# A change to a kernel

A Trainium2 kernel in raw Bass. Each change is traced through the code before it is run; then its result is given, and at the end why.

## The inputs

The reference program's inputs, by name, type and shape:

~~~text
L0_attn_x: float32 [4, 512, 256]
L0_attn_W_K: float32 [16, 128, 256]
L0_attn_W_Q: float32 [16, 128, 256]
L0_attn_W_V: float32 [16, 128, 256]
L0_attn_W_O: float32 [256, 2048]
L0_ffn_down_w: float32 [256, 128]
L0_ffn_down_b: float32 [128]
L0_ffn_up_w: float32 [128, 256]
L0_ffn_up_b: float32 [256]
L0_ffn_router_w: float32 [256, 8]
L0_ffn_router_b: float32 [8]
L0_ffn_shared_w1: float32 [128, 128]
L0_ffn_shared_b1: float32 [128]
L0_ffn_shared_w2: float32 [128, 128]
L0_ffn_shared_b2: float32 [128]
L0_ffn_core_w: float32 [256, 256]
L0_ffn_core_b: float32 [256]
L0_ffn_e0_w1: float32 [128, 128]
L0_ffn_e0_b1: float32 [128]
L0_ffn_e0_w2: float32 [128, 128]
L0_ffn_e0_b2: float32 [128]
L0_ffn_e1_w1: float32 [128, 256]
L0_ffn_e1_b1: float32 [256]
L0_ffn_e1_w2: float32 [256, 128]
L0_ffn_e1_b2: float32 [128]
L0_ffn_e2_w1: float32 [128, 384]
L0_ffn_e2_b1: float32 [384]
L0_ffn_e2_w2: float32 [384, 128]
L0_ffn_e2_b2: float32 [128]
L0_ffn_e3_w1: float32 [128, 512]
L0_ffn_e3_b1: float32 [512]
L0_ffn_e3_w2: float32 [512, 128]
L0_ffn_e3_b2: float32 [128]
L0_ffn_e4_w1: float32 [128, 128]
L0_ffn_e4_b1: float32 [128]
L0_ffn_e4_w2: float32 [128, 128]
L0_ffn_e4_b2: float32 [128]
L0_ffn_e5_w1: float32 [128, 256]
L0_ffn_e5_b1: float32 [256]
L0_ffn_e5_w2: float32 [256, 128]
L0_ffn_e5_b2: float32 [128]
L0_ffn_e6_w1: float32 [128, 384]
L0_ffn_e6_b1: float32 [384]
L0_ffn_e6_w2: float32 [384, 128]
L0_ffn_e6_b2: float32 [128]
L0_ffn_e7_w1: float32 [128, 512]
L0_ffn_e7_b1: float32 [512]
L0_ffn_e7_w2: float32 [512, 128]
L0_ffn_e7_b2: float32 [128]
L0_c: float32 [4, 256]
L0_wmod: float32 [256, 1536]
~~~

## The kernel

This version passes the check below. Parts that the changes do not touch are left out, as marked.

~~~python
from contextlib import ExitStack
import concourse.bass as bass
from concourse import mybir
F32 = mybir.dt.float32
F32R = mybir.dt.float32r
U32 = mybir.dt.uint32
ALU = mybir.AluOpType
ACT = mybir.ActivationFunctionType
AX = mybir.AxisListType
B, S, D, H, DH = 4, 512, 256, 16, 128
NU = B * H
NG = 4
HID = [128, 256, 384, 512, 128, 256, 384, 512]
NC = sum(HID) // 128
ORDER = [3, 2, 0, 1, 4, 5, 6, 7]
PLACE = [n for n, e in enumerate(ORDER) for _ in range(HID[e] // 128)]
LAG = 4
FIRST_ACC = 6
EULER = 2.718281828459045
WARM = 60, 16, 12
INV = 1.0 / float(DH) ** 0.5
BIG = 3.0e38
F_W1, F_DOWN, F_CORE, F_SH1, F_SH2, F_UP, F_RT = 0, 2560, 2816, 3328, 3456, 3584, 3840
F_END = 3856
W2_END = NC * 128
C_ID, C_MASK, C_EXM, C_IOTA, C_COST, C_RB, C_ONE, C_END = 0, 128, 640, 800, 808, 816, 824, 832
B_DOWN, B_SH1, B_B1, B_SH2, B_END = 0, 1, 2, 22, 23
P_OFF = [0, 128, 384, 768]
S_AT = [(1, 0), (2, 256), (1, 128), (0, 0)]
S_ORDER = [(1, [0, 2]), (0, [3]), (2, [1])]
T_BLK = [(0, 4), (4, 3), (8, 2), (7, 1)]
def unit(u):
    return u // 16, (u % 16) // 4, u % 4
# ... lines 34 to 36 left out
    def put(where, i, *events):
        where.setdefault(i, []).extend(events)
# ... lines 39 to 68 left out
        for ev in events:
# ... lines 70 to 73 left out
        def add(*events):
            for ev in events:
                plan.append(ev)
                if steps and ev[0] in ("S", "q", "wo", "z", "v"):
                    plan.extend(steps.pop(0))
# ... lines 79 to 95 left out
    def put(t, j, *events):
        at.setdefault((t, j), []).extend(events)
    def router(b, steps, weights):
        first, exps, rest = steps
        put(*first, ("r", b))
        put(first[0], first[1] + 1, ("rs", b, 1), ("rs", b, 2))
        for c in range(4):
            put(exps[0], exps[1] + c, ("rp", b, c))
        for k, j in enumerate(rest[1], 3):
            put(rest[0], j, ("rs", b, k))
        put(*weights, ("wt", b))
# ... lines 107 to 166 left out
def EXP_OF(n):
    t, j = divmod(n, NC + 1)
    return t, (0 if j == 0 else 1 + PLACE[j - 1])
MISC = {"h": True, "q": True, "k": True, "v": True, "z": True, "wo": False, "h2": True, "r": False,
        "dn": True, "up": False, "wt": False, "D": False, "mg": False, "ms": False, "dt": False}
BY_V = (0, 1, 21, 22)
ACT_NM = ((0, 1), (1, 0), (1, 1), (6, 0), (6, 1), (7, 0), (7, 1))
NB_AT = {0: 1, 1: 2, 6: 3, 7: 4}
OWN = [("acc", B - 1, 8)]
def build(nc, x, ct, wmod, wat, wfa, wfb, cst, bcol, b2, ub, cb, out, scr, scw):
# ... lines 177 to 179 left out
    for n, ev in enumerate(plan):
        if ev[0] in MISC:
# ... lines 182 to 195 left out
    with ExitStack() as ctx:
        def sb(name, cols, dt=F32, parts=128):
            return ctx.enter_context(nc.sbuf_tensor(name, [parts, cols], dt))
        def sem(name):
            return ctx.enter_context(nc.semaphore(name))
        hh, hl = sb("hh", 4096, F32R), sb("hl", 4096, F32R)
        W = [sb("W0", 8192, F32R), sb("W1", 8192, F32R)]
        X = sb("X", 4096)
# ... lines 204 to 215 left out
        sm = sb("sm", 4)
        nb = sb("nb", 4)
        ri = sb("ri", 4)
        wg = sb("wg", 128)
        rt = sb("rt", 256)
        ebase = sb("ebase", 32)
        ru = sb("ru", 32, U32)
        g0 = sb("g0", 20 + 160)
        sb("spare", 8)
        Dz = sb("Dz", 128, mybir.dt.bfloat16)
        Dm = sb("Dm", 128, F32R, parts=96)
        g0z = sb("g0z", 320, F32R)
        with ExitStack() as att:
            def sa(name, cols, dt=F32):
                return att.enter_context(nc.sbuf_tensor(name, [128, cols], dt))
            qk = sa("qk", 2048, F32R)
            PB = sa("PB", 1280)
            pt0 = sa("pth0", 1280, F32R), sa("ptl0", 1280, F32R)
            vh, vl = sa("vh", 2048, F32R), sa("vl", 2048, F32R)
            pt1 = sa("pth1", 1280, F32R), sa("ptl1", 1280, F32R)
            pth, ptl = [pt0[0], pt1[0]], [pt0[1], pt1[1]]
            zt = sa("zt", 2048, F32R)
        ur = sb("ur", 2048, F32R)
        Gr = sb("Gr", 4096, F32R)
        G4h = sb("G4h", 512, F32R)
        gob = sb("gob", 256)
        ol, oh = sb("ol", 512, F32R), sb("oh", 512, F32R)
        wgw, G4l = sb("wgw", 512, F32R), sb("G4l", 512, F32R)
        prod = sb("prod", 1024)
        gxh, gxl = sb("gxh", 2048, F32R), sb("gxl", 2048, F32R)
        PS = [ctx.enter_context(nc.psum_tensor(f"S{n}", [128, 512], F32)) for n in range(3)]
        PT = [ctx.enter_context(nc.psum_tensor(f"T{n}", [128, 512], F32)) for n in range(2)]
        M = [ctx.enter_context(nc.psum_tensor(f"M{n}", [128, 512], F32)) for n in range(3)]
        HID_AT = PS + M[2:]
        ident = cc[:, C_ID:C_ID + 128]
        Yt = gab[:, 1024:2304]
        mask = cc[:, C_MASK:C_MASK + 512]
# ... lines 253 to 260 left out
        s_pt = [sem("s_pt0"), sem("s_pt1")]
        s_ph, s_pl, s_pv = sem("s_ph"), sem("s_pl"), sem("s_pv")
        s_v, s_a, s_mh = sem("s_v"), sem("s_a"), sem("s_mh")
        s_ve, s_r0, s_xn = sem("s_ve"), sem("s_r0"), sem("s_xn")
# ... lines 265 to 276 left out
        s_fin, s_out = sem("s_fin"), sem("s_out")
        def bank(ev):
            return (M + PT)[bank_no[ev]]
        def hi_done(eng, n):
            eng.wait_ge(s_w1, 1) if n == 1 else eng.wait_ge(s_wh, n + (n == 0))
        def lo_done(eng, n):
            if n in BY_V:
                eng.wait_ge(s_wd, 1 + BY_V.index(n))
            else:
                eng.wait_ge(s_wl, n - 1)
        def hT(b, k):
            s = slice(b * 1024 + k * 512, b * 1024 + k * 512 + 512)
            return hh[:, s], hl[:, s]
        def hTc(b, k, c):
            s = slice(b * 1024 + k * 512 + c * 128, b * 1024 + k * 512 + c * 128 + 128)
            return hh[:, s], hl[:, s]
        def wt(slot, at, n):
            return W[slot][:, at:at + n], W[slot][:, 4096 + at:4096 + at + n]
        def z_half(u, c2):
            e = u % 2
            return 2 * e + c2 if u // 2 % 2 == 0 else e + 2 * c2
        def zs(u):
            if u == NU - 2:
                both = ur[:, 1024:2048].rearrange("p (s a n) -> p s a n", s=2, a=2)
                return both[:, :, 0], both[:, :, 1]
            n, m = z_half(u, 0), z_half(u, 1)
            both = zt[:].rearrange("p (s a n) -> p s a n", s=4, a=2)[:, n:m + 1:m - n]
            return both[:, :, 0], both[:, :, 1]
        def zc(u, c2, c):
            if u == NU - 2:
                o = 1024 + c2 * 512 + 128 * c
                return ur[:, o:o + 128], ur[:, o + 256:o + 384]
            o = z_half(u, c2) * 512 + 128 * c
            return zt[:, o:o + 128], zt[:, o + 256:o + 384]
        def P_blocks(i, j0, n):
            a = P_OFF[i] + 128 * j0
            return PB[:, a:a + 128 * n].rearrange("p (j s c) -> p j c s", s=32, c=4)
        def Y_blocks(k, n):
            return Yt.rearrange("p (c k r) -> p k c r", c=4, k=10)[:, k:k + 3 * n - 2:3]
        def pt_block(t, j):
            k, n = T_BLK[j]
            return t[:].rearrange("p (b k r) -> p k b r", b=4, k=10)[:, k:k + n]
        def u_at(t):
            o = (t % 2) * 1024
            return ur[:, o:o + 512], ur[:, o + 512:o + 1024]
        def gx_at(t, k):
            o = (t % 2) * 1024 + k * 512
            return gxh[:, o:o + 512], gxl[:, o:o + 512]
        def acc_at(t):
            return stage[:, 1024 + (t % 2) * 512:1536 + (t % 2) * 512]
        def Gs(n):
            k = (n + 2) % 5
            if k == 4:
                return G4h[:], G4l[:]
            return Gr[:, k * 1024:k * 1024 + 512], Gr[:, k * 1024 + 512:k * 1024 + 1024]
        def wb_at(i):
            o = (i % 4 > 1) * 512
            return (gab if i % 4 in (0, 3) else tmp)[:, o:o + 512]
        def wT(t):
            return rows_r[0:96, (t % 2) * 512:512 + (t % 2) * 512]
        def wF(t):
            return fb[0:8, 0:512]
        def xn_at(ev):
            return stage[:, 0:1024] if ev[:2] in (("h2", 2), ("h2", 3)) else tmp[:]
        def lane(pair, a, n):
            return pair[0][:, a:a + n], pair[1][:, a:a + n]
        def piece(n):
            if n < 16:
                return wat[n // 4][:, (n % 4) * 1024:(n % 4) * 1024 + 1024], (n // 4) % 2, (n % 4) * 1024, 1024
            if n < 20:
                a = (n - 16) * 1024
                w = min(1024, F_END - a)
                return wfa[:, a:a + w], 0, a, w
            a = (n - 20) * 1024
            w = min(1024, W2_END - a)
            return wfb[:, a:a + w], 1, a, w
        def piece_after(n):
            if n < 8:
                return None
            if n < 20:
                return ("wo", 8 * (n // 4) - 9, 1)
            return (("q", NU - 1), ("k", NU - 1), ("v", NU // 2 - 1, 1))[n - 20]
        tmp_read = [use[("h", b, 1)] + 1 for b in range(B)] + [use[("h2", b, 1)] + 1 for b in range(B)]
        block = ctx.enter_context(nc.Block())
        @block.sync
        def _(sp):
            def load(n):
                src, _, _, w = piece(n)
                sp.dma_start(stage[:, (n % 2) * 1024:(n % 2) * 1024 + w], src).then_inc(s_st[n % 2], 16)
            def load_x(b):
                sp.dma_start(X[:, b * 1024:b * 1024 + 1024], x[:, b * 1024:b * 1024 + 1024]).then_inc(s_x[b], 16)
# ... lines 368 to 376 left out
            for ev in plan:
# ... lines 378 to 389 left out
                elif ev[0] == "wl":
                    i = ev[1]
                    sp.wait_ge(s_ws[i // 8], 16)
                    if i in (0, 3):
                        sp.wait_ge(me, use[("wo", NU // 2 - 5 + 4 * (i == 3), 1)] + 1)
                    elif i < 3:
                        sp.wait_ge(mf, use[("h2", 1, 1)] + 1)
# ... lines 397 to 400 left out
                elif ev[0] == "tr":
# ... lines 402 to 405 left out
                    for b in range(4):
                        src = Yt[32 * b:32 * b + 32, :].rearrange("p (c n) -> p c n", c=4)
                        sp.dma_start(ptl[u % 2][:, 320 * b:320 * b + 320].bitcast(F32), src).then_inc(s_pt[u % 2], 16)
                elif ev == ("z", NU - 1):
                    sp.wait_ge(s_gd, 32)
                    sp.wait_ge(s_pt[1], 64 * (NU // 2))
                    flat = scr[1].rearrange("(o b) n -> o (b n)", o=1)
                    sp.dma_start(gab[:, 1024:2048], flat.broadcast_to([128, 1024])).then_inc(s_gb, 16)
# ... lines 414 to 420 left out
        def _(pool):
# ... lines 422 to 430 left out
            for ev in plan:
                if ev[0] == "st" and ev[2] == 3:
                    if ln_no == 0:
                        pool.wait_ge(s_mh, 2)
# ... lines 435 to 437 left out
                if ev[0] == "mg":
                    rg, g1, g2 = fb[0:4, 0:512], gab[0:4, 0:512], gab[0:4, 512:1024]
                    pool.wait_ge(s_ob, 2)
                    pool.wait_ge(me, use[ev] + 1)
                    pool.tensor_scalar(g2, rg, 0.0, 0.5, ALU.is_ge, ALU.subtract).then_inc(s_gr, 1)
                    pool.wait_ge(s_gr, 1)
                    pool.tensor_tensor(g1, rg, g2, ALU.mult).then_inc(s_gr, 1)
# ... lines 445 to 451 left out
                if ev[0] == "mh":
                    pool.wait_ge(s_gd, 32)
                    flat = scr[0].rearrange("(o b) n -> o (b n)", o=1)
                    pool.dma_start(gab[:, 0:1024], flat.broadcast_to([128, 1024])).then_inc(s_g, 16)
                if ev[0] == "acc" and ev[2] > 0 and ev not in OWN:
                    _, t, e = ev
                    i = 8 * t + e - 1
                    pool.wait_ge(s_ac, acc_no[(t, e)] + 1)
                    pool.wait_ge(s_pa, i) if i else None
                    pool.tensor_tensor(acc_at(t), acc_at(t), prod[:, (i % 2) * 512:(i % 2) * 512 + 512],
                                       ALU.add).then_inc(s_pa, 1)
                if ev[0] == "rp" or ev[0] == "rs" and ev[2] == 9:
                    pool.wait_ge(s_rt, 15 * ev[1] + (3 if ev[0] == "rp" else 10))
                    if ev[0] == "rp":
                        w, dst, src = 8, rt[:, 64 + 8 * ev[2]:72 + 8 * ev[2]], rt[:, 32 + 8 * ev[2]:40 + 8 * ev[2]]
                    else:
                        w, dst, src = 4, rt[:, 168:172], rt[:, 160:164]
                    pool.tensor_tensor(dst, ebase[:, 0:w], src, ALU.pow).then_inc(s_le, 1)
                if ev == ("wh", 1):
                    _, slot, a, w = piece(1)
                    pool.wait_ge(s_st[1], 16)
                    pool.tensor_copy(wt(slot, a, w)[0], stage[:, 1024:2048]).then_inc(s_w1, 1)
                if ev[0] == "wh" and ev[1] not in BY_V:
                    n = ev[1]
                    _, slot, a, w = piece(n)
                    hi, lo = wt(slot, a, w)
                    hi_done(pool, n)
                    pool.tensor_tensor(lo, stage[:, (n % 2) * 1024:(n % 2) * 1024 + w], hi.bitcast(F32),
                                       ALU.subtract).then_inc(s_wl, 1)
                if ev[0] == "wx" or ev[0] == "wo" and ("wx",) + ev[1:] not in plan:
                    _, p, c2 = ev
                    a = unit(2 * p)[1] * 1024 + c2 * 512
                    pool.wait_ge(me, use[("wo", p, c2)] + 1)
                    if p:
                        pool.wait_ge(s_y, 2 * p + c2 - 1)
                    pool.tensor_tensor(X[:, a:a + 512], X[:, a:a + 512], fb[:, c2 * 512:c2 * 512 + 512],
                                       ALU.add).then_inc(s_y, 1)
                if ev[0] == "pt":
                    u = ev[1]
                    for c in range(0 if u == NU - 2 else 2):
                        s = slice(640 * c, 640 * c + 640)
                        pool.wait_ge(s_ph, 2 * u + c + 1)
                        pool.tensor_tensor(ptl[u % 2][:, s], ptl[u % 2][:, s].bitcast(F32),
                                           pth[u % 2][:, s].bitcast(F32), ALU.subtract).then_inc(s_pl, 1)
                if ev[0] == "hs":
                    _, t, k = ev
                    pool.wait_ge(me, use[("h2", t, 1)] + 1)
                    pool.wait_ge(mf, use[("h2", 3, 1)] + 1)
                    a, l = hT(t, k)
                    pool.wait_ge(s_xg, 2 * t + k)
                    pool.tensor_tensor(stage[:, 0:512], a.bitcast(F32), l.bitcast(F32), ALU.add).then_inc(s_hs, 1)
                if ev[0] == "xb":
                    t = ev[1]
                    g = gab[:, 1024 + t * 256:1280 + t * 256]
                    if t:
                        pool.wait_ge(s_xb, 2 * t)
                    pool.wait_ge(s_xn, 2 * (B + t) + 2)
                    pool.wait_ge(s_gb, 16)
                    pool.tensor_tensor(gob[:], oub[:], g, ALU.mult).then_inc(s_xb, 1)
                    pool.wait_ge(s_xb, 2 * t + 1)
                    y = X[:, t * 1024:t * 1024 + 1024].rearrange("p (a n) -> p a n", a=4)
                    gg = gob[:].rearrange("p (a n) -> p a n", a=1)
                    pool.tensor_tensor(y, y, gg.broadcast_to([128, 4, 256]), ALU.add).then_inc(s_xb, 1)
                if ev[0] == "up" and ev[1] < B - 1:
                    _, t, c = ev
                    y = X[:, t * 1024 + c * 512:t * 1024 + c * 512 + 512]
# ... lines 518 to 521 left out
        def _(act):
            act.dma_start(sil[:, 0:8], ct).then_inc(s_ct, 16)
            def exps(u, ns):
                for n in ns:
                    bk, chunks = S_ORDER[n]
                    act.wait_ge(s_M, 3 * u + n + 1)
                    if u > 0 and n == 0:
                        act.wait_ge(s_ty, u)
                    for i in chunks:
                        w = 128 * (i + 1)
                        a = S_AT[i][1]
                        ins = act.activation(PB[:, P_OFF[i]:P_OFF[i] + w], PS[bk][:, a:a + w], ACT.Exp,
                                             bias=nb[:, i:i + 1], scale=-1.0, accum_out=sm[:, i:i + 1])
                    ins.then_inc(s_E, 1)
            for ev in plan:
# ... lines 537 to 540 left out
                elif kind == "b1":
                    act.wait_ge(s_bc, 16)
                    act.activation(g0[:, 0:20], bc[:, B_B1:B_B1 + 20], ACT.Gelu).then_inc(s_g0, 1)
                elif kind == "wh" and ev[1] != 1:
                    n = ev[1]
                    _, slot, a, w = piece(n)
                    act.wait_ge(s_st[n % 2], 16 * (n // 2 + 1))
                    if piece_after(n):
                        act.wait_ge(mf, use[piece_after(n)] + 1)
                    act.copy(wt(slot, a, w)[0], stage[:, (n % 2) * 1024:(n % 2) * 1024 + w]).then_inc(s_wh, 1)
                elif kind == "nm" and ev[1:] in ACT_NM:
                    _, n, k = ev
                    b = n % B
                    dst = stage if n >= 6 else tmp
                    act.wait_ge(s_nb, NB_AT[n])
                    if n == 6:
                        act.wait_ge(s_wd, 1 + BY_V.index(22))
                    elif n and k == 0:
                        act.wait_ge(mf, tmp_read[n - 1])
                    for c in (2 * k, 2 * k + 1):
                        s = slice(b * 1024 + 256 * c, b * 1024 + 256 * c + 256)
                        ins = act.activation(dst[:, 256 * c:256 * c + 256], X[:, s], ACT.Identity,
                                             bias=rs[:, 8 + c:9 + c], scale=rs[:, 4 + c:5 + c])
                    ins.then_inc(s_xn, 1)
                elif kind in ("h", "h2"):
# ... lines 566 to 569 left out
                        act.wait_ge(s_mc, 1)
                    bias = modt[:, o + 4 * k + b:o + 4 * k + b + 1]
                    scale = modt[:, o + 8 + 4 * k + b:o + 9 + 4 * k + b]
                    act.activation(hT(b, k)[0], bank(ev)[:], ACT.Identity, bias=bias, scale=scale).then_inc(mh, 1)
                    act.activation(bank(ev)[:], bank(ev)[:], ACT.Identity, bias=bias, scale=scale).then_inc(s_v, 1)
                elif kind == "norm":
                    u = ev[1]
                    act.wait_ge(s_ri, u + 1)
                    for i in (1, 0, 2, 3):
                        p = PB[:, P_OFF[i]:P_OFF[i] + 128 * (i + 1)]
                        act.activation(p, p, ACT.Copy, scale=ri[:, i:i + 1]).then_inc(s_P3, 1)
                elif kind in ("q", "k", "v", "z"):
                    act.wait_ge(mf, use[ev] + 1)
                    if kind == "q":
                        dst = qk[:, 0:512]
                    elif kind == "k":
                        dst = qk[:, 1024:1536]
                    elif kind == "v":
                        o = (ev[1] % 2) * 1024 + ev[2] * 512
                        dst = vh[:, o:o + 512]
                    else:
                        dst = zs(ev[1])[0]
                    src = bank(ev)[:].rearrange("p (s n) -> p s n", s=2) if kind == "z" else bank(ev)[:]
                    act.copy(dst, src).then_inc(mh, 1)
                    if kind == "q" and ev[1] >= 2:
                        exps(ev[1] - 1, [1, 2])
                elif kind == "ex" or kind == "S" and ev[1] < NU - 1:
                    u = ev[1]
                    exps(u, [0] if 1 <= u < NU - 1 else [0, 1, 2])
                elif kind == "ra":
                    act.wait_ge(s_rt, 3)
                    act.activation(rt[:, 64:96], rt[:, 32:64], ACT.Exp).then_inc(s_ra, 1)
                elif kind == "pt":
                    u = ev[1]
                    act.wait_ge(s_pt[u % 2], 64 * (u // 2 + 1))
                    for c in range(2):
                        s = slice(640 * c, 640 * c + 640)
                        act.copy(pth[u % 2][:, s], ptl[u % 2][:, s].bitcast(F32)).then_inc(s_ph, 1)
                elif kind == "dn":
                    t = ev[1]
                    act.wait_ge(mf, use[ev] + 1)
                    if t:
                        act.wait_ge(me, use[("dn", t - 1)] + 1)
                    act.activation(u_at(t)[0], bank(ev)[:], ACT.Gelu,
                                   bias=bc[:, B_DOWN:B_DOWN + 1]).then_inc(mh, 1)
                    act.activation(bank(ev)[:], bank(ev)[:], ACT.Gelu,
                                   bias=bc[:, B_DOWN:B_DOWN + 1]).then_inc(s_v, 1)
                elif kind == "gx":
                    _, t, k = ev
                    act.wait_ge(s_xl, 2 * t + k)
                    if t >= 2:
                        act.wait_ge(mf, use[("up", t - 2, 1)] + 1)
                    act.wait_ge(s_hs, 2 * t + k + 1)
                    act.activation(stage[:, 512:1024], stage[:, 0:512], ACT.Gelu).then_inc(s_v, 1)
                    act.activation(gx_at(t, k)[0], stage[:, 0:512], ACT.Gelu).then_inc(s_xg, 1)
                elif kind == "w1":
# ... lines 626 to 628 left out
                    if n == 3:
                        act.wait_ge(s_ty, NU)
                    act.wait_ge(s_f1, n + 1)
                    act.activation(Gs(n)[0], HID_AT[n % 4][:], ACT.Gelu, bias=bias).then_inc(s_gh, 1)
                    act.activation(HID_AT[n % 4][:], HID_AT[n % 4][:], ACT.Gelu, bias=bias).then_inc(s_v, 1)
        @block.tensor
        def _(pe):
            def mm3(o, lhs, rhs, start, stop, **kw):
                pe.matmul(o, lhs[0], rhs[0], start=start, stop=False, **kw)
                pe.matmul(o, lhs[0], rhs[1], start=False, stop=False, **kw)
                return pe.matmul(o, lhs[1], rhs[0], start=False, stop=stop, **kw)
            pe.wait_ge(s_z, 1)
            def warm(n):
                for _ in range(n):
                    pe.matmul(PT[0][:, 0:128], Dz[:], Dz[:], start=True, stop=True)
            warm(WARM[0])
            ln_no = 0
            for ev in plan:
                kind = ev[0]
                if kind in MISC:
                    m = use[ev]
                    o = bank(ev)
                    if used_before[ev] and kind != "dt":
                        pe.wait_ge(me, use[used_before[ev]] + 1)
                if kind == "mod":
# ... lines 654 to 688 left out
                elif kind in ("q", "k"):
# ... lines 690 to 695 left out
                    for k in range(2):
                        if k and h == 0:
                            pe.wait_ge(me, use[("h", b, 1)] + 1)
                        ins = mm3(o[:], wt(g % 2, a + 512 * k, 128), hT(b, k), k == 0, k == 1)
                    ins.then_inc(mf, 1)
                elif kind == "v":
                    _, p, c2 = ev
                    g, b, h = unit(2 * p)
                    lo_done(pe, 4 * g + 2)
                    for c in range(2):
                        for k in range(2):
                            ins = mm3(o[:, 256 * c:256 * c + 256], hTc(b, k, 2 * c2 + c),
                                      wt(g % 2, 2048 + 512 * k + 128 * h, 256), k == 0, k == 1)
                    ins.then_inc(mf, 1)
                elif kind == "S":
                    u = ev[1]
                    pe.wait_ge(me, use[("k", u)] + 1)
                    if u == 0:
                        pe.wait_ge(s_mc, 1)
                    q = (qk[:, 0:512], qk[:, 512:1024])
                    kk = (qk[:, 1024:1536], qk[:, 1536:2048])
                    for n, (bk, chunks) in enumerate(S_ORDER):
                        if u > 0:
                            pe.wait_ge(s_E, 3 * u - 3 + n + 1)
                        for i in chunks:
                            a, w = S_AT[i][1], 128 * (i + 1)
                            ins = mm3(PS[bk][:, a:a + w], lane(q, 128 * i, 128), lane(kk, 0, w), True, True)
                        ins.then_inc(s_S, 1)
                elif kind == "z":
                    u = ev[1]
                    h = u % 4
                    pe.wait_ge(me, use[("v", u // 2, 1)] + 1)
                    va = (u // 2 % 2) * 1024 + (u % 2) * 128
                    if u == NU - 2:
                        pe.wait_ge(s_pv, 2)
                    else:
                        pe.wait_ge(s_pl, 2 * u + 2 - 2 * (u > NU - 2))
                    for j in range(4):
                        ins = mm3(o[:, 128 * j:512], (vh[:, va + 256 * j:va + 256 * j + 128],
                                                      vl[:, va + 256 * j:va + 256 * j + 128]),
                                  (pt_block(pth[u % 2], j), pt_block(ptl[u % 2], j)), j == 0, j == 3)
                    ins.then_inc(mf, 1)
                elif kind == "wo":
                    _, p, c2 = ev
                    g = unit(2 * p)[0]
                    pe.wait_ge(me, use[("z", 2 * p + 1)] + 1)
                    lo_done(pe, 4 * g + 3)
                    for c in range(2):
                        for n in range(2):
                            h = (2 * p + n) % 4
                            ins = mm3(o[:, 256 * c:256 * c + 256], zc(2 * p + n, c2, c),
                                      wt(g % 2, 3072 + 256 * h, 256), n == 0, n == 1)
                    ins.then_inc(mf, 1)
                elif kind == "r":
                    b = ev[1]
                    lo_done(pe, 19)
                    pe.wait_ge(me, use[("h2", b, 1)] + 1)
                    both = W[0][:].rearrange("p (a n) -> p a n", a=2)
                    for c in range(4):
                        oo = o[:, 16 * c:16 * c + 16].rearrange("p (a n) -> p a n", a=2)
                        for k in range(2):
                            l, w = hTc(b, k, c), both[:, :, F_RT + 8 * k:F_RT + 8 * k + 8]
                            pe.matmul(oo, l[0], w, start=(k == 0), stop=False)
                            ins = pe.matmul(oo, l[1], w, start=False, stop=(k == 1))
                    ins.then_inc(mf, 1)
                elif kind == "dn":
# ... lines 762 to 764 left out
                    for k in range(2):
                        ins = mm3(o[:], wt(0, F_DOWN + 128 * k, 128), hT(t, k), k == 0, k == 1)
                    ins.then_inc(mf, 1)
                elif kind == "w1":
# ... lines 769 to 776 left out
                    else:
                        pe.wait_ge(s_E, 3 * NU)
                    a = F_SH1 if j == 0 else F_W1 + 128 * (j - 1)
                    mm3(HID_AT[n % 4][:], wt(0, a, 128), u_at(t), True, True).then_inc(s_f1, 1)
                elif kind == "w2":
                    n = ev[1]
                    t, j = divmod(n, NC + 1)
                    X_ = acc_no[EXP_OF(n)]
                    first, last = first_chunk[EXP_OF(n)] == n, last_chunk[EXP_OF(n)] == n
                    pe.wait_ge(s_gl, n + 1)
                    if t == 0 and j and (j - 1) % 8 == 0:
                        lo_done(pe, 20 + (j - 1) // 8)
                    if first:
                        pe.wait_ge(s_ac, X_ - 1) if X_ >= 2 else pe.wait_ge(me, use[last_of[3 + X_]] + 1)
                    w = wt(0, F_SH2, 128) if j == 0 else wt(1, 128 * (j - 1), 128)
                    ins = mm3(PT[X_ % 2][:], w, Gs(n), first, last)
                    if last:
                        ins.then_inc(s_o, 1)
                elif kind == "dta":
                    o = bank(("dt",))
                    if ev[1] == 0:
                        lo_done(pe, 22)
# ... lines 799 to 821 left out
                elif kind == "ug":
                    _, t, c2 = ev
                    o = bank(("up", t, c2))
                    pe.wait_ge(me, use[used_before[("up", t, c2)]] + 1)
                    pe.wait_ge(s_xl, 2 * t + 2)
                    for c in range(2):
# ... lines 828 to 831 left out
                elif kind == "up":
                    _, t, c2 = ev
                    pe.wait_ge(s_xl, 2 * t + 2)
                    for c in range(2):
                        cx = 2 * c2 + c
                        oo = o[:, 256 * c:256 * c + 256]
                        for k in range(2 if t < B - 1 else 0):
                            mm3(oo, lane(gx_at(t, k), 128 * cx, 128), wt(0, F_CORE + 256 * k, 256), k == 0, False)
                        pe.wait_ge(s_oc, t + 1 + (c2 if t == B - 1 else 0))
                        ins = mm3(oo, lane((oh, ol), 128 * cx, 128), wt(0, F_UP, 256), False, c == 1 or t < B - 1)
                    ins.then_inc(mf, 1)
        @block.vector
        def _(v):
            chain = [0]
            s_l = ctx.enter_context(nc.semaphore("s_l"))
            def link(ins):
                chain[0] += 1
                ins.then_inc(s_l, 1)
                v.wait_ge(s_l, chain[0])
            def bcast(ap, shape):
                return ap.broadcast_to(shape)
            def per(ap):
                return bcast(ap.rearrange("p (a n) -> p a n", n=1), [128, 4, 8])
# ... lines 855 to 914 left out
            def silu():
                v.wait_ge(s_ct, 16)
                v.wait_ge(s_sil, 1)
                link(v.tensor_scalar(sil[:, 16:24], sil[:, 8:16], 1.0, None, ALU.add))
                link(v.reciprocal(sil[:, 16:24], sil[:, 16:24]))
                v.tensor_tensor(sil[:, 16:24], sil[:, 16:24], sil[:, 0:8], ALU.mult).then_inc(s_sil, 1)
            xv = 0
            for ev in plan:
# ... lines 923 to 929 left out
                elif kind == "mg":
# ... lines 931 to 934 left out
                    v.wait_ge(mf, use[ev] + 1)
                    v.tensor_copy(fb[0:4, 0:512], bank(ev)[0:4, :]).then_inc(me, 1)
                elif kind == "ms":
                    v.wait_ge(mf, use[ev] + 1)
                    v.tensor_copy(modt[:, 16:24], bank(ev)[:, 0:8])
                    v.tensor_scalar(modt[:, 24:32], bank(ev)[:, 8:16], 1.0, None, ALU.add).then_inc(me, 1)
                elif kind == "wh" and ev[1] in BY_V:
                    n = ev[1]
                    _, slot, a, w = piece(n)
                    hi, lo = wt(slot, a, w)
                    hi_done(v, n)
                    v.tensor_tensor(lo, stage[:, (n % 2) * 1024:(n % 2) * 1024 + w], hi.bitcast(F32), ALU.subtract)\
                     .then_inc(s_wd, 1)
                elif kind == "silu":
                    silu()
                elif kind == "st":
                    _, n, k = ev
                    b = n % B
                    if k == 0:
# ... lines 954 to 957 left out
                        if n:
                            v.wait_ge(s_xn, 2 * n)
                    if n == 0 and k == 1:
                        v.wait_ge(s_xh, 16)
                    if k < 2:
# ... lines 963 to 973 left out
                elif kind == "nb":
                    n = ev[1]
                    v.wait_ge(s_r0, n + 1)
                    v.scalar_tensor_tensor(out=rs[:, 8:12], in0=mv[:, 0:8:2], scalar=-1.0, in1=rs[:, 4:8],
                                           op0=ALU.mult, op1=ALU.mult).then_inc(s_nb, 1)
                elif kind == "nm" and ev[1:] not in ACT_NM:
                    _, n, k = ev
                    b = n % B
                    dst = tmp[:]
                    if n:
                        v.wait_ge(mf, tmp_read[n - 1])
                    v.wait_ge(s_r0, n + 1)
                    for c in (2 * k, 2 * k + 1):
                        ins = v.tensor_scalar(dst[:, 256 * c:256 * c + 256],
                                              X[:, b * 1024 + 256 * c:b * 1024 + 256 * c + 256],
                                              mv[:, 2 * c:2 * c + 1], rs[:, 4 + c:5 + c], ALU.subtract, ALU.mult)
                    ins.then_inc(s_xn, 1)
                elif kind in ("h", "h2"):
                    _, b, k = ev
                    hi, lo = hT(b, k)
                    xv += 1
                    v.wait_ge(mh, rd[ev] + 1)
                    v.wait_ge(s_v, xv)
                    v.tensor_tensor(lo, bank(ev)[:], hi.bitcast(F32), ALU.subtract).then_inc(me, 1)
                elif kind in ("q", "k", "v", "z"):
                    v.wait_ge(mh, rd[ev] + 1)
                    if kind == "q":
                        hi, lo = qk[:, 0:512], qk[:, 512:1024]
                    elif kind == "k":
                        hi, lo = qk[:, 1024:1536], qk[:, 1536:2048]
                    elif kind == "v":
                        o = (ev[1] % 2) * 1024 + ev[2] * 512
                        s = slice(o, o + 512)
                        hi, lo = vh[:, s], vl[:, s]
                    else:
                        hi, lo = zs(ev[1])
                    src = bank(ev)[:].rearrange("p (s n) -> p s n", s=2) if kind == "z" else bank(ev)[:]
                    v.tensor_tensor(lo, src, hi.bitcast(F32), ALU.subtract).then_inc(me, 1)
                elif kind == "S":
                    u = ev[1]
                    if u > 0:
                        v.wait_ge(s_E, 3 * u)
                    else:
                        v.wait_ge(s_c, 16)
                    for n, (bk, chunks) in enumerate(S_ORDER):
                        v.wait_ge(s_S, 3 * u + n + 1)
                        for i in chunks:
                            a, w = S_AT[i][1], 128 * (i + 1)
                            ins = v.tensor_tensor_reduce(PS[bk][:, a:a + w], PS[bk][:, a:a + w],
                                                         mask[:, 512 - w:512], -INV, BIG, ALU.add, ALU.min,
                                                         nb[:, i:i + 1])
                        ins.then_inc(s_M, 1)
                elif kind == "ri":
                    u = ev[1]
                    v.wait_ge(s_E, 3 * u + 3)
                    if u:
                        v.wait_ge(s_P3, 4 * u)
                    v.reciprocal(ri[:], sm[:]).then_inc(s_ri, 1)
                elif kind == "ty":
                    u = ev[1]
                    if u:
                        v.wait_ge(s_pt[(u - 1) % 2], 64 * ((u - 1) // 2 + 1))
                    for n, i in enumerate((1, 0, 2)):
                        v.wait_ge(s_P3, 4 * u + n + 1)
                        v.transpose(Y_blocks(i, i + 1), P_blocks(i, 0, i + 1))
                    v.wait_ge(s_P3, 4 * u + 4)
                    v.transpose(Y_blocks(3, 3), P_blocks(3, 0, 3))
                    v.transpose(Y_blocks(7, 1), P_blocks(3, 3, 1)).then_inc(s_ty, 1)
                elif ev == ("pt", NU - 2):
                    for c in range(2):
                        s = slice(640 * c, 640 * c + 640)
                        v.wait_ge(s_ph, 2 * NU - 3 + c)
                        v.tensor_tensor(ptl[0][:, s], ptl[0][:, s].bitcast(F32), pth[0][:, s].bitcast(F32),
                                        ALU.subtract).then_inc(s_pv, 1)
                elif kind == "wo":
                    _, p, c2 = ev
                    b = unit(2 * p)[1]
                    v.wait_ge(mf, use[ev] + 1)
                    if p:
                        v.wait_ge(s_y, 2 * p + c2 - 1)
                    if p == 0:
                        v.wait_ge(s_g, 16)
                    if p == NU // 2 - 1:
                        v.wait_ge(s_ws[0], 16)
                    ga = gab[:, b * 256:b * 256 + 256].rearrange("p (a n) -> p a n", a=1)
                    v.tensor_tensor(fb[:, c2 * 512:c2 * 512 + 512].rearrange("p (a n) -> p a n", a=2),
                                    bank(ev)[:].rearrange("p (a n) -> p a n", a=2), bcast(ga, [128, 2, 256]),
                                    ALU.mult).then_inc(me, 1)
                elif kind in ("r", "rs"):
                    b, k = ev[1], (0 if kind == "r" else ev[2])
                    if (b, k) == (0, 10):
                        v.tensor_scalar(wgw[:, 0:384], cc[:, 0:384], 0.0, None, ALU.mult)
# ... lines 1066 to 1070 left out
                elif kind == "d0":
# ... lines 1072 to 1082 left out
                    else:
                        v.wait_ge(s_d0, 2)
                        v.tensor_tensor(z3[:, :, 8:16], gz, z3[:, :, 0:8].bitcast(F32), ALU.subtract).then_inc(s_gz, 1)
                elif kind == "dta" and ev[1] == 2:
                    o = bank(("dt",))
                    v.wait_ge(s_dt, 1)
                    dx = bx[32:48, :]
                    link(v.tensor_copy(dx, o[0:16, 0:128]))
                    v.tensor_tensor(dx, o[0:16, 128:256], dx, ALU.add).then_inc(s_dc, 1)
                elif kind == "dt":
                    o = bank(ev)
                    v.wait_ge(mf, use[ev] + 1)
                    link(v.tensor_copy(Dm[0:8, :], o[0:8, 256:384]))
                    v.tensor_copy(Dm[64:72, :], o[0:8, 256:384])
                    v.tensor_tensor(Dm[32:40, :], o[0:8, 256:384], Dm[0:8, :].bitcast(F32), ALU.subtract).then_inc(me, 1)
                elif kind == "wt":
                    v.wait_ge(mf, use[ev] + 1)
                    if ev[1] == 0:
                        v.wait_ge(s_y, 2 * (NU // 2 - 2) + 1)
                    else:
                        v.wait_ge(s_ws[ev[1] - 1], 16)
                    if ev[1] >= 2:
                        v.wait_ge(mf, use[("D", ev[1] - 2)] + 1)
                        v.wait_ge(s_fin, 2 * ev[1] - 3)
                    o = bank(ev)
                    link(v.tensor_copy(wT(ev[1]), o[0:96, :]))
                    v.tensor_tensor(wF(ev[1]), o[0:8, :], wT(ev[1])[64:72, :].bitcast(F32), ALU.add).then_inc(me, 1)
                elif kind == "D":
                    t = ev[1]
                    if t == 0:
                        v.wait_ge(s_pa, 8)
                        v.wait_ge(mf, use[ev] + 1)
                        v.tensor_tensor(acc_at(t), acc_at(t), bank(ev)[:], ALU.add).then_inc(me, 1)
                    else:
                        v.wait_ge(mf, use[ev] + 1)
                        if t >= 2:
                            v.wait_ge(s_oc, t - 1)
                        v.tensor_scalar(acc_at(t), bank(ev)[:], bc[:, B_SH2:B_SH2 + 1], None, ALU.add).then_inc(me, 1)
                elif kind == "acc" and ev not in OWN:
                    _, t, e = ev
# ... lines 1123 to 1154 left out
                elif kind == "o":
# ... lines 1156 to 1161 left out
                    link(v.tensor_copy(oh[:], acc_at(t)))
                    v.tensor_tensor(ol[:], acc_at(t), oh[:].bitcast(F32), ALU.subtract).then_inc(s_oc, 1)
                elif kind == "dn":
                    v.wait_ge(mh, rd[ev] + 1)
                    xv += 1
                    v.wait_ge(s_v, xv)
                    hi, lo = u_at(ev[1])
                    v.tensor_tensor(lo, bank(ev)[:], hi.bitcast(F32), ALU.subtract).then_inc(me, 1)
                elif kind == "gx":
                    _, t, k = ev
# ... lines 1172 to 1174 left out
                    hi, lo = gx_at(t, k)
                    v.tensor_tensor(lo, stage[:, 512:1024], hi.bitcast(F32), ALU.subtract).then_inc(s_xl, 1)
                elif kind == "w1":
                    n = ev[1]
# ... lines 1179 to 1181 left out
                    hi, lo = Gs(n)
                    v.tensor_tensor(lo, HID_AT[n % 4][:], hi.bitcast(F32), ALU.subtract).then_inc(s_gl, 1)
                elif kind == "up":
                    _, t, c2 = ev
# ... lines 1186 to 1188 left out
                    if t:
                        v.wait_ge(s_fin, 2 * t - 1 + c2)
                    elif c2 == 0:
                        v.wait_ge(s_gb, 16)
# ... lines 1193 to 1202 left out
def kernel(**inputs):
# ... lines 1204 to 1206 left out
    A = {k: np.asarray(v) for k, v in inputs.items()}
    f = "L0_ffn_"
    def rowsplit(w):
        k = w.shape[0] // 128
        return w.reshape(k, 128, -1).transpose(1, 0, 2).reshape(128, -1)
    def perhead(w):
        return w.reshape(4, 4, 128, 2, 128).transpose(0, 4, 3, 1, 2).reshape(4, 128, 1024)
# ... lines 1214 to 1231 left out
    cst[32:48, C_ONE:C_ONE + 8] = np.tile(np.eye(8), (2, 1))
# ... lines 1233 to 1235 left out
    ins = {
        "x": rowsplit(A["L0_attn_x"].reshape(2048, 256)),
        "ct": rowsplit(np.ascontiguousarray(A["L0_c"].T)),
        "wmod": np.concatenate([rowsplit(wm[:, 0:512]), rowsplit(wm[:, 512:])], 1),
        "wat": wat, "wfa": wfa, "wfb": wfb, "cst": cst, "bcol": bcol, "b2": b2,
        "ub": A[f + "up_b"][None], "cb": A[f + "core_b"][None],
# ... lines 1242 to 1244 left out
    for name, a in ins.items():
        arrays["in_" + name] = np.ascontiguousarray(a)
        aps[name] = nc.dram_tensor("in_" + name, a.shape, F32, kind="ExternalInput").ap()
    out = nc.dram_tensor("out_0", (128, 4096), F32, kind="ExternalOutput").ap()
    scr = nc.dram_tensor("scr", (2, 4, 256), F32, kind="Internal").ap()
    scw = nc.dram_tensor("scw", (8 * B, 512), F32, kind="Internal").ap()
# ... lines 1251 to 1255 left out
~~~

## The check

Each version is built for the chip and then run in the instruction-level simulator with its race detector on. The run must end, and the outputs must be finite and agree with the reference within bounds. A version can fail by a data race, a semaphore race, a deadlock, NaN or inf, wrong values, a read of memory that it has not written, or a refusal by the build. The simulator fills memory that was never written with NaN and refuses most reads of bytes that still belong to an earlier tile.

## Change 1, to the kernel above

~~~diff
--- before.py
+++ after.py
@@ -231,7 +231,8 @@
             qk = sa("qk", 2048, F32R)
             PB = sa("PB", 1280)
             pt0 = sa("pth0", 1280, F32R), sa("ptl0", 1280, F32R)
-            vh, vl = sa("vh", 2048, F32R), sa("vl", 2048, F32R)
+            vh, v3 = zip(*((sa(f"vh{n}", 768, F32R), sa(f"v3{n}", 256)) for n in range(2)))
+            vl = sa("vl0", 1024, F32R), sa("vl1", 1024, F32R)
             pt1 = sa("pth1", 1280, F32R), sa("ptl1", 1280, F32R)
             pth, ptl = [pt0[0], pt1[0]], [pt0[1], pt1[1]]
             zt = sa("zt", 2048, F32R)
@@ -292,6 +293,9 @@
             return hh[:, s], hl[:, s]
         def wt(slot, at, n):
             return W[slot][:, at:at + n], W[slot][:, 4096 + at:4096 + at + n]
+        def v_at(p, c2):
+            s = slice(512 * c2, 512 + 256 * c2)
+            return vh[p % 2][:, s], vl[p % 2][:, s]
         def z_half(u, c2):
             e = u % 2
             return 2 * e + c2 if u // 2 % 2 == 0 else e + 2 * c2
@@ -313,6 +317,9 @@
             return PB[:, a:a + 128 * n].rearrange("p (j s c) -> p j c s", s=32, c=4)
         def Y_blocks(k, n):
             return Yt.rearrange("p (c k r) -> p k c r", c=4, k=10)[:, k:k + 3 * n - 2:3]
+        def pt_part(t, c):
+            return t[:].rearrange("p (b n) -> p b n", b=4)[:, :, 0:224] if c == 0 else \
+                t[:].rearrange("p (b n) -> p b n", b=4)[:, :, 256:320]
         def pt_block(t, j):
             k, n = T_BLK[j]
             return t[:].rearrange("p (b k r) -> p k b r", b=4, k=10)[:, k:k + n]
@@ -488,11 +495,11 @@
                                        ALU.add).then_inc(s_y, 1)
                 if ev[0] == "pt":
                     u = ev[1]
+                    hi, lo = pth[u % 2], ptl[u % 2]
                     for c in range(0 if u == NU - 2 else 2):
-                        s = slice(640 * c, 640 * c + 640)
                         pool.wait_ge(s_ph, 2 * u + c + 1)
-                        pool.tensor_tensor(ptl[u % 2][:, s], ptl[u % 2][:, s].bitcast(F32),
-                                           pth[u % 2][:, s].bitcast(F32), ALU.subtract).then_inc(s_pl, 1)
+                        pool.tensor_tensor(pt_part(lo, c), pt_part(lo, c).bitcast(F32), pt_part(hi, c).bitcast(F32),
+                                           ALU.subtract).then_inc(s_pl, 1)
                 if ev[0] == "hs":
                     _, t, k = ev
                     pool.wait_ge(me, use[("h2", t, 1)] + 1)
@@ -585,11 +592,13 @@
                     elif kind == "k":
                         dst = qk[:, 1024:1536]
                     elif kind == "v":
-                        o = (ev[1] % 2) * 1024 + ev[2] * 512
-                        dst = vh[:, o:o + 512]
+                        dst = v_at(ev[1], ev[2])[0]
                     else:
                         dst = zs(ev[1])[0]
                     src = bank(ev)[:].rearrange("p (s n) -> p s n", s=2) if kind == "z" else bank(ev)[:]
+                    if kind == "v" and ev[2] == 1:
+                        act.copy(v3[ev[1] % 2][:], bank(ev)[:, 256:512])
+                        src = bank(ev)[:, 0:256]
                     act.copy(dst, src).then_inc(mh, 1)
                     if kind == "q" and ev[1] >= 2:
                         exps(ev[1] - 1, [1, 2])
@@ -603,8 +612,7 @@
                     u = ev[1]
                     act.wait_ge(s_pt[u % 2], 64 * (u // 2 + 1))
                     for c in range(2):
-                        s = slice(640 * c, 640 * c + 640)
-                        act.copy(pth[u % 2][:, s], ptl[u % 2][:, s].bitcast(F32)).then_inc(s_ph, 1)
+                        act.copy(pt_part(pth[u % 2], c), pt_part(ptl[u % 2], c).bitcast(F32)).then_inc(s_ph, 1)
                 elif kind == "dn":
                     t = ev[1]
                     act.wait_ge(mf, use[ev] + 1)
@@ -725,15 +733,19 @@
                     u = ev[1]
                     h = u % 4
                     pe.wait_ge(me, use[("v", u // 2, 1)] + 1)
-                    va = (u // 2 % 2) * 1024 + (u % 2) * 128
-                    if u == NU - 2:
-                        pe.wait_ge(s_pv, 2)
-                    else:
-                        pe.wait_ge(s_pl, 2 * u + 2 - 2 * (u > NU - 2))
-                    for j in range(4):
-                        ins = mm3(o[:, 128 * j:512], (vh[:, va + 256 * j:va + 256 * j + 128],
-                                                      vl[:, va + 256 * j:va + 256 * j + 128]),
-                                  (pt_block(pth[u % 2], j), pt_block(ptl[u % 2], j)), j == 0, j == 3)
+                    e, va = u // 2 % 2, (u % 2) * 128
+                    for c in range(2):
+                        if u == NU - 2:
+                            pe.wait_ge(s_pv, c + 1)
+                        else:
+                            pe.wait_ge(s_pl, 2 * u + 1 + c - 2 * (u > NU - 2))
+                        if c == 1:
+                            pe.matmul(o[:, 384:512], v3[e][:, va:va + 128], pt_block(ptl[u % 2], 3).bitcast(F32),
+                                      start=False, stop=False)
+                        for j in ((0, 1), (2,))[c]:
+                            s = slice(va + 256 * j, va + 256 * j + 128)
+                            ins = mm3(o[:, 128 * j:512], (vh[e][:, s], vl[e][:, s]),
+                                      (pt_block(pth[u % 2], j), pt_block(ptl[u % 2], j)), j == 0, j == 2)
                     ins.then_inc(mf, 1)
                 elif kind == "wo":
                     _, p, c2 = ev
@@ -1002,12 +1014,12 @@
                     elif kind == "k":
                         hi, lo = qk[:, 1024:1536], qk[:, 1536:2048]
                     elif kind == "v":
-                        o = (ev[1] % 2) * 1024 + ev[2] * 512
-                        s = slice(o, o + 512)
-                        hi, lo = vh[:, s], vl[:, s]
+                        hi, lo = v_at(ev[1], ev[2])
                     else:
                         hi, lo = zs(ev[1])
                     src = bank(ev)[:].rearrange("p (s n) -> p s n", s=2) if kind == "z" else bank(ev)[:]
+                    if kind == "v" and ev[2] == 1:
+                        src = bank(ev)[:, 0:256]
                     v.tensor_tensor(lo, src, hi.bitcast(F32), ALU.subtract).then_inc(me, 1)
                 elif kind == "S":
                     u = ev[1]
@@ -1041,10 +1053,9 @@
                     v.transpose(Y_blocks(7, 1), P_blocks(3, 3, 1)).then_inc(s_ty, 1)
                 elif ev == ("pt", NU - 2):
                     for c in range(2):
-                        s = slice(640 * c, 640 * c + 640)
                         v.wait_ge(s_ph, 2 * NU - 3 + c)
-                        v.tensor_tensor(ptl[0][:, s], ptl[0][:, s].bitcast(F32), pth[0][:, s].bitcast(F32),
-                                        ALU.subtract).then_inc(s_pv, 1)
+                        v.tensor_tensor(pt_part(ptl[0], c), pt_part(ptl[0], c).bitcast(F32),
+                                        pt_part(pth[0], c).bitcast(F32), ALU.subtract).then_inc(s_pv, 1)
                 elif kind == "wo":
                     _, p, c2 = ev
                     b = unit(2 * p)[1]
~~~

### Trace

**Step 1. The diff, hunk by hunk.**
- Allocation: `vh` (2048 F32R) becomes `vh0`, `vh1` (768 F32R each) plus `v30`, `v31` (256 F32 each). `vl` becomes two 1024-column F32R tensors.
- `v_at(p, c2)`: gives hi/lo slices of slot p%2, `512*c2 : 512+256*c2`.
- `pt_part(t, c)`: per group of 320 columns, 0:224 or 256:320.
- Pool `pt`: the subtraction runs on `pt_part`; increments `s_pl`.
- ACT `v`: for c2 = 1 an extra copy of bank columns 256:512 into `v3`, then 0:256 into `vh`; `mh`.
- ACT `pt`: copies by `pt_part`; `s_ph`.
- PE `z`: two phases with separate waits on `s_pl`/`s_pv`. Block 3 becomes one fp32 matmul, and the order is 0, 1, 3, 2.
- DVE `v`: subtracts only 0:256 for c2 = 1; `me`.
- DVE `pt` for NU-2: by `pt_part`; `s_pv`.

**Step 2. Do the new tensors move anything that later tensors overlay?**
Columns are counted from the end of `qk`. Before: PB 0–1280, pth0 to 2560, ptl0 to 3840, vh to 5888, vl to 7936. Now vh0 is 3840–4608, v30 4608–4864, vh1 4864–5632, v31 5632–5888, vl0 5888–6912, vl1 6912–7936. The generator makes `vh0, v30, vh1, v31` in that order, and `zip` yields two pairs. The total is unchanged at 4096 columns, so pt1 and zt keep their addresses, and `gob` (4608–4864) lies on the bytes of v30, formerly `vh[768:1024]`. Each byte of v3 was written by ACT and read by PE at the same events as before, so the overlay relations carry over in kind. Some waits for those overlays are in left-out lines; none of the printed ones is removed.

**Step 3. Do `v_at` slices match the chunks?**
For c2 = 0 the slice is 0:512, 512 wide, matching the bank. For c2 = 1 it is 512:768, 256 wide, and both ACT and DVE set `src` to `bank[:, 0:256]`. PE `v` writes `o[:, 256*c:...]` from `hTc(b, k, 2*c2+c)`, so c2 = 1 holds chunk 2 at 0:256 and chunk 3 at 256:512. Chunk 3 goes to `v3`. In `z`, j = 2 reads va+512 to va+640 with va 0 or 128, at most 768, exactly the end of `vh0`. Head choice in `v3` is `va:va+128`, the same pairing. The shapes agree.

**Step 4. Is `v3` complete before PE reads it?**
ACT issues `act.copy(v3...)` with no increment, then `act.copy(dst, src).then_inc(mh, 1)`. The Trainium skill's PSUM page describes the ScalarE queue as strict FIFO, so the second copy's completion follows the first's. DVE waits `mh`, subtracts and increments `me`; PE waits `me, use[("v", u // 2, 1)] + 1`. The chain covers the v3 write. The bank is likewise released only by that `me`, after both ACT reads, so the next PE write into it cannot meet the v3 copy. DVE reads the bank only after `mh`, so the two readers do not collide there.

**Step 5. Can v3 be overwritten too early?**
v3[0] is written at p = 0, 2, …, 30 and v3[1] at p = 1, …, 31. For p = 2, c2 = 1, ACT first does `act.wait_ge(mf, use[ev] + 1)`, a count that PE reaches in its own order. The guard against z(0) and z(1) is therefore the place of v(2,1) in the plan. The plan is left out; the old code wrote those bytes at that same event after that same wait, and v3 is read at the same `z` events. The c2 = 0 half of vh is written earlier still, so v3 is not the tighter case.

**Step 6. Do the pt parts cover every block that the three-term products read?**
A group of 320 is ten blocks of 32. `T_BLK`: j = 0 is k 0–3 (0:128), j = 1 is k 4–6 (128:224), j = 2 is k 8–9 (256:320), j = 3 is k 7 (224:256). Part 0 covers j = 0 and 1; part 1 covers j = 2. Columns 224:256 of pth are never written now; are they read? `pt_block(pth, j)` is called only for j in (0, 1) and (2,). They are not read. In ptl these columns keep the DMA's raw fp32 values, since neither Pool nor DVE subtracts there. The fp32 matmul reads exactly that, as F32: the full P.

**Step 7. Is the raw block landed, and held, when PE reads it?**
The DMA adds 4·16 = 64 to `s_pt[u % 2]`; ACT waits `64 * (u // 2 + 1)`, increments `s_ph`, Pool or DVE waits on it, and PE waits on `s_pl`/`s_pv`. The fp32 matmul sits under `if c == 1`, after these. The next overwrite is the `tr` DMA of u+2; its guard is in left-out lines, and that guard already had to cover ptl reads by z(u). PE still increments `mf` on the last matmul, j = 2, and matmuls complete in program order, so the earlier j = 3 read is covered.

**Step 8. Semaphore values.**
NU = 64.
- u = 0: waits `s_pl` 1, then 2; Pool gives 1 and 2.
- u = 30: 61 and 62, as given.
- u = 61: 123 and 124.
- u = 62: Pool gives none (`range(0 ...)`), DVE waits `s_ph` 125 and 126, gives `s_pv` 1 and 2; PE waits c+1.
- u = 63: Pool gives 125 and 126; PE waits 126+1+c-2 = 125, 126.

Each semaphore has one incrementing engine, so no wait can be met by another. Part 1 of Pool, DVE or ACT needs nothing from the half-finished `z`, so the split cannot close a cycle.

**Step 9. PSUM accumulation with the new order.**
j = 0 starts over `o[:, 0:512]`, clearing the bank and setting all 512 columns' bits. j = 1 adds on 128:512. The fp32 matmul adds on 384:512 with `start=False`. j = 2 adds on 256:512, and its last term carries stop (`j == 2`). Does j = 3 belong only to 384:512? `Y_blocks(7, 1)` is filled from `P_blocks(3, 3, 1)`, query chunk 3 and key chunk 3, so the columns are right. No second start occurs in the group.

**Step 10. Operand legality.**
v3 is F32 and `ptl` is bitcast to F32, so both operands of the new matmul are fp32. The stationary operand is 128×128; the moving one is [128,1,4,32], 128 columns, the form j = 3 already had; the output is fp32 in one bank. Its inputs are not tagged F32R, so no rounded producer is needed. The F32R reads of ptl now touch only columns written through F32R outputs. Pool touches SBUF only. The `pt_part` patterns are three-dimensional, in place with identical read and write patterns, and bitcast keeps the element size. Mixing fp32 and fp32r matmuls in one group is something the Trainium skill does not rule on; both accumulate in fp32.

**Step 11. Accuracy.**
The dropped split replaces hi·hi + hi·lo + lo·hi by one fp32 product of unsplit values, at least as close to the reference.

**Step 12. Weighing.**
Nothing traced fails. The riskiest new access is PE's read of raw ptl columns 224:256 together with v3; it is closed by the `s_pl`/`s_pv` wait with c = 1 and by `pe.wait_ge(me, use[("v", u // 2, 1)] + 1)`. Remaining doubt lies in left-out lines that might still use the old `vh`/`vl` and in builder checks on the fp32 matmul. The forecast is that the version should pass.

Verdict before the run: it passes the check (chance of passing: 88 in 100).

### Result

The version passed the check. It also gave the right result on a Trainium2 chip.

## Why change 1 passed

A near version read memory that it had not written, or went out of bounds:

~~~text
RuntimeError: Attempt to read data for sbuf tensor vl (id: 42) accessed memory that's potentially conflicting with
  - G4l (line 198, 
~~~

From that version to this one (the hunks that bear on the fault; 4 others are left out):

~~~diff
--- before.py
+++ after.py
@@ -232,5 +232,6 @@
             PB = sa("PB", 1280)
             pt0 = sa("pth0", 1280, F32R), sa("ptl0", 1280, F32R)
-            vh, v3, vl = sa("vh", 1536, F32R), sa("v3", 512), sa("vl", 2048, F32R)
+            vh, v3 = zip(*((sa(f"vh{n}", 768, F32R), sa(f"v3{n}", 256)) for n in range(2)))
+            vl = sa("vl0", 1024, F32R), sa("vl1", 1024, F32R)
             pt1 = sa("pth1", 1280, F32R), sa("ptl1", 1280, F32R)
             pth, ptl = [pt0[0], pt1[0]], [pt0[1], pt1[1]]
@@ -294,6 +295,6 @@
             return W[slot][:, at:at + n], W[slot][:, 4096 + at:4096 + at + n]
         def v_at(p, c2):
-            o = (p % 2) * 768 + c2 * 512
-            return slice(o, o + 512 - 256 * c2)
+            s = slice(512 * c2, 512 + 256 * c2)
+            return vh[p % 2][:, s], vl[p % 2][:, s]
         def z_half(u, c2):
             e = u % 2
~~~

The weak place is the memory that the attention tensors share with the later ones. After `att` closes, `ur` starts where `qk` started. Counted from there, `G4l` takes columns 8448 to 8960 and `vl` starts at 7936.

The near version kept one `vl` of 2048 but addressed it with `o = (p % 2) * 768 + c2 * 512`. Its slot 1 began at 8704, so vl[768:1024], the j = 0 chunk of both heads, lay on the last 256 columns of `G4l`. Pair 31, units 62 and 63, uses slot 1 and is still live while the tail begins. `Gs(n)` picks `G4l` at n = 2. The message names exactly `vl` against `G4l`; the read is likely PE's in z(62) or z(63).

This version's line `vl = sa("vl0", 1024, F32R), sa("vl1", 1024, F32R)` puts slot 1 at 8960 to 9984, over `prod` only, as in the passing kernel. The `zip` line keeps vh0 with v30 and vh1 with v31, so slot 1 on the high side starts at 6912, where `ol` starts, and stays off `gob` (6656 to 6912). The rule comes from the message: the simulator refuses most reads under the old name of bytes that a later tensor has since written. The plan that orders w1 against z is left out.

The trace in hindsight. Step 2 decided it: its sums, counted from the end of `qk`, put vl1 at 5888+1024 = 6912, the old slot 1 address, and v30 on `gob`, as vh[768:1024] was. It stopped short of naming `G4l`, or that pair 31 in slot 1 is the one alive in the tail, and step 12 ranked the raw ptl read above this. Recounted, step 8's values hold: 61 and 62 at u = 30, 125 and 126 at u = 63. Steps 2, 5 and 7 leaned on guards in left-out lines. The result settles for this build the doubts about leftover `vh`/`vl` uses and the fp32 matmul inside an fp32r group, and the chip run gave right values too.

To carry over. When a change repacks a double-buffered tensor whose memory later tensors reuse, recompute each slot's address and check that the slot live last overlaps only the later tensors it overlapped before. An unchanged total size does not show this.
